# A change to a kernel

A Trainium2 kernel in Tile for eight cores. Each change is traced through the code before it is run; then its result is given, and at the end why.

## The inputs

From the reference program:

~~~python
kernel_name = 'mk_xattn_ffn_d1_seqx_r8_a82ac8'
~~~

The reference program's inputs, by name, type and shape, before any split over the cores:

~~~text
x: bfloat16 [4, 256, 512]
ctx_4096: bfloat16 [4, 1601, 512]
L0_xattn_Wq: bfloat16 [1536, 512]
L0_xattn_Wk: bfloat16 [384, 512]
L0_xattn_Wv: bfloat16 [384, 512]
L0_xattn_Wo: bfloat16 [512, 1536]
L0_ffn_W_gate: bfloat16 [512, 8]
L0_ffn_b_gate: bfloat16 [8]
L0_ffn_W_e: bfloat16 [8, 512, 512]
L0_ffn_b_e: bfloat16 [8, 512]
~~~

## The kernel

This version passes the check below.

~~~python
import concourse.bass as bass
import concourse.tile as tile
from concourse.masks import make_identity
from concourse import mybir
from concourse.libnrt import (
    TRN2_NUM_CORES_PER_NODE as NODE,
    PhysicalAddress,
    get_dma_mask_from_physical,
    logical_to_physical_core_id,
)
from concourse.kernels.custom_comms.operand import DstId, remote_transfer
BF = mybir.dt.bfloat16
F32 = mybir.dt.float32
U32 = mybir.dt.uint32
AF = mybir.ActivationFunctionType
ALU = mybir.AluOpType
ENG = mybir.EngineType
AX = mybir.AxisListType
D, S_CTX, NQ, HD = 512, 1601, 256, 96
NKEY = S_CTX + NQ
NT = 15
LAST = NKEY - 14 * 128
NE = 8
ALL = [list(range(8))]
def input_shard_spec():
    b = ("core_a", "core_b")
    return {"x": (b, None, None), "ctx_4096": (b, None, None)}
def ksz(t):
    return LAST if t == NT - 1 else 128
def kernel(tc, ins, outs):
    nc = tc.nc
    x, ctx = ins["x"], ins["ctx_4096"]
    wq, wk, wv, wo = (ins["L0_xattn_" + n] for n in ("Wq", "Wk", "Wv", "Wo"))
    wg, bg, we, be = (ins["L0_ffn_" + n] for n in ("W_gate", "b_gate", "W_e", "b_e"))
    out = outs[0]
    scale = 1.0 / (HD ** 0.5)
    with (
        tc.sbuf_pool(name="c", bufs=1) as cp,
        tc.sbuf_pool(name="w", bufs=2) as wp,
        tc.psum_pool(name="ps", bufs=1) as pp,
        tc.tile_pool(name="dr", bufs=1, space=bass.MemoryType.DRAM) as dp,
    ):
        def ps_s():
            return pp.tile([128, 2, 512], F32, name="ps_s", tag="s", bufs=3)
        def ps_m(dt=F32):
            return pp.tile([128, 2048 // mybir.dt.size(dt)], dt, name="ps_m", tag="m", bufs=2)
        ident = cp.tile([128, 128], BF, name="ident")
        make_identity(nc, ident[:])
        ones = cp.tile([1, 128], BF, name="ones")
        nc.vector.memset(ones[:], 1.0)
        nhalf = cp.tile([128, 1], F32, name="nhalf")
        nc.vector.memset(nhalf[:], -0.5)
        iota = cp.tile([128, NE], F32, name="iota")
        for e in range(NE):
            nc.gpsimd.memset(iota[:, e : e + 1], float(e))
        V = cp.tile([128, NT, 2, 98], BF, name="V")
        nc.gpsimd.memset(V[:, :, :, 96:97], 1.0)
        warm = cp.tile([1, 1], F32, name="warm")
        nc.vector.memset(warm[:], 0.0)
        nc.scalar.activation(warm[:], warm[:], AF.Exp)
        hT = cp.tile([128, 4, 1872], BF, name="hT")
        wkT = cp.tile([128, 4, 192], BF, name="wkT")
        wvT = cp.tile([128, 4, 192], BF, name="wvT")
        wqT = cp.tile([128, 2, 4, 384], BF, name="wqT")
        woT = cp.tile([128, 6, 512], BF, name="woT")
        xt = cp.tile([128, 2, 512], BF, name="xt")
        xo = cp.tile([128, 512], BF, name="xo")
        nc.scalar.dma_start(out=xt[:, 0, :], in_=x[0, 0:128, :])
        nc.scalar.dma_start(out=xt[:, 1, :], in_=x[0, 128:256, :])
        def tr_in(o, i_):
            nc.sync.dma_start_transpose(out=o, in_=i_)
        tr_in(hT[:, :, 0:512], ctx[0, 0:512, :])
        hb = nc.sync.partition_id() % 2
        hb_pe = nc.tensor.partition_id() % 2
        tr_in(wkT[:], wk[bass.ds(hb * 192, 192), :])
        tr_in(wqT[:, 0], wq[bass.ds(hb * 768, 384), :])
        tr_in(wvT[:], wv[bass.ds(hb * 192, 192), :])
        tr_in(hT[:, :, 512:1024], ctx[0, 512:1024, :])
        tr_in(wqT[:, 1], wq[bass.ds(hb * 768 + 384, 384), :])
        tr_in(hT[:, :, 1024:1600], ctx[0, 1024:1600, :])
        tr_in(woT[:], wo[:, bass.ds(hb * 768, 768)])
        wet = cp.tile([128, NE, 4, 512], BF, name="wet")
        nc.sync.dma_start(out=xo[:], in_=x[0, bass.ds(hb * 128, 128), :])
        for e in range(NE):
            nc.sync.dma_start(out=wet[:, e], in_=we[e].rearrange("(c p) h -> p c h", p=128))
        xn = cp.tile([128, 2, 512], BF, name="xn")
        xst = cp.tile([128, 2, 6], F32, name="xst")
        xmv = cp.tile([128, 2, 2], F32, name="xmv")
        xrs = cp.tile([128, 2, 2], F32, name="xrs")
        dpw = cp.tile([128, 2], F32, name="dpw")
        nc.gpsimd.memset(dpw[:], 1.0)
        nc.gpsimd.tensor_tensor(dpw[:, 1:2], dpw[:, 0:1], nhalf[:], op=ALU.pow)
        for i in range(2):
            nc.vector.bn_stats(xst[:, i, :], xt[:, i, :])
            nc.vector.bn_aggr(xmv[:, i, :], xst[:, i, :])
        nc.vector.tensor_scalar(xrs[:, 0, :], xmv[:, :, 1], 1e-5, None, op0=ALU.add)
        nc.gpsimd.tensor_tensor(xrs[:, 1, :], xrs[:, 0, :], nhalf[:].to_broadcast([128, 2]), op=ALU.pow)
        for i in range(2):
            nc.vector.tensor_scalar(xn[:, i, :], xt[:, i, :], xmv[:, i, 0:1], xrs[:, 1, i : i + 1], op0=ALU.subtract, op1=ALU.mult)
        with nc.allow_non_contiguous_dma(reason="one row"):
            nc.gpsimd.dma_start(
                out=hT[:, :, 1600:1601],
                in_=ctx[0, 1600:1601, :].rearrange("o (c p) -> p c o", p=128),
            )
        wgt = cp.tile([128, 4, NE], BF, name="wgt")
        bgt = cp.tile([1, NE], BF, name="bgt")
        bet = cp.tile([1, NE, 512], BF, name="bet")
        nc.gpsimd.dma_start(out=wgt[:], in_=wg[:, :].rearrange("(c p) e -> p c e", p=128))
        nc.gpsimd.dma_start(out=bgt[:], in_=bg[:].rearrange("(o e) -> o e", o=1))
        nc.gpsimd.dma_start(out=bet[:], in_=be[:, :].rearrange("(o e) h -> o e h", o=1))
        def ln_transpose():
            for i in range(2):
                pt = ps_m(BF)
                for c in range(4):
                    nc.tensor.transpose(pt[:, c * 128 : (c + 1) * 128], xn[:, i, c * 128 : (c + 1) * 128], ident[:])
                (nc.scalar.copy if i else nc.vector.tensor_copy)(
                    hT[:, :, S_CTX + i * 128 : S_CTX + (i + 1) * 128],
                    pt[:, 0:512].rearrange("p (c t) -> p c t", c=4),
                )
        KT = cp.tile([HD, 2, 1872], BF, name="KT")
        QT = cp.tile([HD, 2, 2, 4, 128], BF, name="QT")
        def kk(u, i):
            k0 = i * 512
            n = min(512, NKEY - k0)
            pst = ps_s()[0:HD, 0, 0:n]
            for c in range(4):
                nc.tensor.matmul(pst, wkT[:, c, u * HD : u * HD + HD], hT[:, c, k0 : k0 + n], start=(c == 0), stop=(c == 3))
            nc.vector.tensor_copy(KT[:, u, k0 : k0 + n], pst)
        def qq(u, half):
            pst = ps_s()[0:HD, 0, :]
            tok = S_CTX + 128 * (hb_pe if half else 1 - hb_pe)
            for a in range(4):
                for c in range(4):
                    nc.tensor.matmul(
                        pst[:, a * 128 : a * 128 + 128], wqT[:, u, c, a * HD : a * HD + HD], hT[:, c, bass.ds(tok, 128)],
                        start=(a == 0 and c == 0), stop=(c == 3), skip_group_check=True,
                    )
            nc.vector.tensor_copy(QT[:, u, half].rearrange("p a q -> p (a q)"), pst)
        def v_job(t, pst, col):
            n = ksz(t)
            for c in range(4):
                nc.tensor.matmul(
                    pst[0:n, col : col + 192], hT[:, c, t * 128 : t * 128 + n], wvT[:, c, :],
                    start=(c == 0 and col == 0), stop=(c == 3), skip_group_check=True,
                )
        def v_pair(r):
            pst = ps_s()[:, 0, :]
            ts_ = [t for t in (2 * r, 2 * r + 1) if t < NT]
            for k, t in enumerate(ts_):
                v_job(t, pst, k * 192)
            n = ksz(ts_[-1])
            nc.vector.tensor_copy(
                V[0:n, ts_[0] : ts_[-1] + 1, :, 0:96],
                pst[0:n, 0 : 192 * len(ts_)].rearrange("p (t u d) -> p t u d", t=len(ts_), u=2),
            )
        On = cp.tile([128, 2, 768], BF, name="On")
        OT = cp.tile([128, 2, 6, 128], BF, name="OT")
        def s_round(u, half, r):
            buf = ps_s()
            P = wp.tile([128, 2, 512], BF, name="P", tag="P", bufs=4)
            ts_ = [t for t in (2 * r, 2 * r + 1) if t < NT]
            for k, t in enumerate(ts_):
                nc.tensor.matmul(
                    buf[0 : ksz(t), k, :], KT[:, u, t * 128 : t * 128 + ksz(t)], QT[:, u, half], start=True, stop=True
                )
            n, m = ksz(ts_[-1]), len(ts_)
            nc.scalar.activation(P[0:n, 0:m, :], buf[0:n, 0:m, :], AF.Exp, scale=scale)
            return P
        def av(u, r, P, po):
            for k in range(2):
                t = 2 * r + k
                if t >= NT:
                    continue
                n = ksz(t)
                for a in range(4):
                    nc.tensor.matmul(
                        po[:, a * 97 : a * 97 + 97], P[0:n, k, a * 128 : (a + 1) * 128], V[0:n, t, u, 0:97],
                        start=(t == 0 and a == 0), stop=(t == NT - 1), skip_group_check=True,
                    )
        def o_norm_last(u, half, po):
            pv = po[:, 0:388].rearrange("p (a d) -> p a d", a=4)
            r = wp.tile([128, 4], F32, name="rl", tag="rl")
            nc.vector.reciprocal(r[:], pv[:, :, 96])
            nc.vector.tensor_tensor(
                On[:, half, u * 384 : u * 384 + 384].rearrange("p (a d) -> p a d", a=4),
                pv[:, :, 0:96], r[:].unsqueeze(2).to_broadcast([128, 4, 96]), op=ALU.mult,
            )
        def o_norm(u, half, po):
            pv = po[:, 0:388].rearrange("p (a d) -> p a d", a=4)
            l = pv[:, :, 96]
            r = wp.tile([128, 4, 3], F32, name="r", tag="r")
            nc.vector.tensor_scalar(r[:, :, 0], l, 1e-25, 1e25, op0=ALU.max, op1=ALU.min)
            nc.vector.tensor_tensor(r[:, :, 1], r[:, :, 0], l, op=ALU.is_equal)
            nc.vector.tensor_tensor(r[:, :, 0], r[:, :, 1], l, op=ALU.mult)
            nc.vector.reciprocal(r[:, :, 2], r[:, :, 0])
            nc.vector.tensor_tensor(
                On[:, half, u * 384 : u * 384 + 384].rearrange("p (a d) -> p a d", a=4),
                pv[:, :, 0:96], r[:, :, 2:3].to_broadcast([128, 4, 96]), op=ALU.mult,
            )
        def o_trans(u, half):
            pt = ps_m(BF)
            for j in range(3):
                nc.tensor.transpose(pt[:, j * 128 : (j + 1) * 128], On[:, half, u * 384 + j * 128 : u * 384 + (j + 1) * 128], ident[:])
            nc.vector.tensor_copy(OT[:, half, 3 * u : 3 * u + 3, :], pt[:, 0:384].rearrange("p (j q) -> p j q", j=3))
        def o_proj(half, py, js, first, last):
            for j in js:
                nc.tensor.matmul(py, OT[:, half, j, :], woT[:, j, :], start=(first and j == js[0]), stop=(last and j == js[-1]))
        recv = cp.tile([128, 2, 512], BF, name="recv")
        ypart = cp.tile([128, 2, 512], BF, name="ypart")
        def send(stream, shared, plan):
            with tc.collective(replica_groups=ALL, shared_outs=[shared], sems=1, stream=stream) as cc:
                for arm in tc.SwitchCoreId([ENG.Pool], n=4 * NODE):
                    phys = [logical_to_physical_core_id(lg, arm.node_id_4 & 1, trn_type="TRN2") for lg in range(NODE)]
                    me = phys.index(arm.pa.phys)
                    rank, base = me % 8, me - me % 8
                    to, src, dst, expect = plan(rank)
                    mask = get_dma_mask_from_physical(arm.pa.phys, phys[base + to])
                    pa = PhysicalAddress.from_phys(phys[base + to])
                    cc.remote_dma_fused([
                        remote_transfer(
                            dst_ids=[DstId(rid=pa.rid, pnc=pa.pnc)], dma_engine_mask=mask,
                            remote_sem=cc.sems[0].sem, src=src, dst=dst,
                        )
                    ])
                    n_inc = sum(
                        bin(get_dma_mask_from_physical(phys[base + f], arm.pa.phys)).count("1") for f in expect
                    )
                    if n_inc:
                        cc.wait_inc(cc.sems[0], n_inc, acquire=[shared])
        warm_t = cp.tile([128, 512], BF, name="warm_t")
        nc.vector.memset(warm_t[:], 0.0)
        def keep_warm(n, pst, cols=512):
            for _ in range(n):
                nc.tensor.matmul(pst[:, 0:cols], warm_t[:, 0:128], warm_t[:, 0:cols], start=True, stop=True, skip_group_check=True)
        order = tc.manual_schedule(engines={ENG.PE})
        order.__enter__()
        keep_warm(11, ps_m())
        kk(0, 0)
        ln_transpose()
        qq(0, 1)
        fill_s = {(0, r): [lambda r=r: v_pair(r + 1)] for r in range(7)}
        fill = {
            (0, 0): lambda: kk(0, 1), (0, 2): lambda: kk(0, 2), (0, 4): lambda: kk(0, 3), (0, 5): lambda: qq(0, 0),
            (1, 0): lambda: qq(1, 0), (1, 1): lambda: kk(1, 0), (1, 3): lambda: kk(1, 1), (1, 5): lambda: kk(1, 2),
            (1, 7): lambda: kk(1, 3), (2, 3): lambda: qq(1, 1),
        }
        passes = [(0, 1), (0, 0), (1, 0), (1, 1)]
        seq = [(p, i) for p in range(4) for i in range(8)]
        po = None
        late = {}
        def late_pass(p):
            u, half = passes[p]
            o_trans(u, half)
            if p == 2:
                py = ps_m()
                o_proj(half, py[:, 0:512], range(6), True, True)
                nc.vector.tensor_copy(ypart[:, 0, :], py[:, 0:512])
                nc.vector.tensor_tensor(ypart[:, 1, :], py[:, 0:512], ypart[:, 0, :], op=ALU.subtract)
                nc.gpsimd.tensor_copy(recv[:, 0, 0:1], woT[:, 5, 511:512])
                send("pair", recv[:], lambda r: (r ^ 1, ypart[:], recv[:], [r ^ 1]))
        P = {seq[0]: s_round(0, 1, 0)}
        v_pair(0)
        for k, (p, i) in enumerate(seq):
            u, half = passes[p]
            if k + 1 < len(seq):
                p2, i2 = seq[k + 1]
                P[p2, i2] = s_round(*passes[p2], i2)
            for f in fill_s.get((p, i), []):
                f()
            if i == 0:
                po = ps_m()
            if k == len(seq) - 1:
                py = [ps_s()[:, 0, 0:256], ps_m()[:, 0:256]]
                for h in range(2):
                    cs = slice(h * 256, h * 256 + 256)
                    nc.tensor.matmul(py[h], ident[:], xo[:, cs], start=True, stop=False)
                    for j in range(3):
                        nc.tensor.matmul(py[h], OT[:, 1, j, :], woT[:, j, cs], start=False, stop=False)
                    for q in range(2):
                        nc.tensor.matmul(py[h], ident[:], recv[:, q, cs], start=False, stop=False)
            av(u, i, P[p, i], po)
            if (p, i) in fill:
                fill[p, i]()
            if i == 1 and p > 0:
                late_pass(p - 1)
            if i == 7:
                (o_norm_last if p == 3 else o_norm)(u, half, po)
        x1 = cp.tile([128, 512], F32, name="x1")
        nc.gpsimd.tensor_copy(dpw[:, 1:2], recv[:, 0, 0:1])
        nc.gpsimd.tensor_tensor(dpw[:, 1:2], dpw[:, 0:1], nhalf[:], op=ALU.pow)
        xc = cp.tile([128, 512], F32, name="xc")
        xhl = cp.tile([128, 2, 512], BF, name="xhl")
        xT = cp.tile([128, 2, 4, 128], BF, name="xT")
        CH = [(0, 256, (2, 2, 2, 2)), (256, 128, (4, 4)), (384, 128, (4, 2, 2))]
        banks = [[], [], []]
        def bias(ch, tl):
            c0, w, per = CH[ch]
            k = len(banks[ch])
            e0, n = sum(per[:k]), per[k]
            banks[ch].append(tl[:, 0 : n * w])
            nc.tensor.matmul(banks[ch][k], ones[:], bet[:, e0 : e0 + n, c0 : c0 + w], start=True, stop=False)
        def ffn(ch, k):
            c0, w, per = CH[ch]
            e0, n = sum(per[:k]), per[k]
            for c in range(4):
                nc.tensor.matmul(
                    banks[ch][k], xT[:, 0, c, :], wet[:, e0 : e0 + n, c, c0 : c0 + w], start=False, stop=(c == 3),
                )
        sA, sB = ps_s(), ps_s()
        keep_warm(1, sA[:, 0, :])
        for k in range(2):
            bias(0, sA[:, k, :])
        o_trans(1, 1)
        for c0 in (0, 256):
            for j in range(3, 6):
                nc.tensor.matmul(py[c0 // 256], OT[:, 1, j, :], woT[:, j, c0 : c0 + 256], start=False, stop=(j == 5))
        st = wp.tile([128, 2, 6], F32, name="st2")
        mv = wp.tile([128, 2], F32, name="mv2")
        rs = wp.tile([128, 2], F32, name="rs2")
        for hf in range(2):
            nc.vector.bn_stats(st[:, hf, :], py[hf])
        nc.vector.bn_aggr(mv[:], st[:])
        nc.vector.tensor_scalar(rs[:, 1:2], mv[:, 1:2], 1e-5, None, op0=ALU.add)
        nc.gpsimd.tensor_tensor(rs[:, 0:1], rs[:, 1:2], nhalf[:], op=ALU.pow)
        for h in range(2):
            cs = slice(h * 256, h * 256 + 256)
            nc.vector.tensor_scalar(xc[:, cs], py[h], mv[:, 0:1], None, op0=ALU.subtract)
            nc.scalar.copy(x1[:, cs], py[h])
        keep_warm(5, sB[:, 0, :])
        for k in range(2):
            bias(0, sB[:, k, :])
        for c0 in (0, 256):
            nc.vector.tensor_scalar(xhl[:, 0, c0 : c0 + 256], xc[:, c0 : c0 + 256], rs[:, 0:1], None, op0=ALU.mult)
        def x_trans(k):
            pt = ps_m(BF)
            for c in range(4):
                nc.tensor.transpose(pt[:, c * 128 : (c + 1) * 128], xhl[:, k, c * 128 : (c + 1) * 128], ident[:])
            ptv = pt[:, 0:512].rearrange("p (c t) -> p c t", c=4)
            if k:
                nc.vector.tensor_copy(xT[:, k], ptv)
            else:
                nc.vector.tensor_copy(xT[:, k, 0:2], ptv[:, 0:2])
                nc.scalar.copy(xT[:, k, 2:4], ptv[:, 2:4])
        x_trans(0)
        nc.vector.scalar_tensor_tensor(
            xhl[:, 1, :], xc[:], rs[:, 0:1], xhl[:, 0, :], op0=ALU.mult, op1=ALU.subtract
        )
        sC = ps_s()
        for k in range(2):
            bias(1, sC[:, k, :])
        zt = {}
        def relu(ch, k):
            c0, w, per = CH[ch]
            for j in range(per[k]):
                e = sum(per[:k]) + j
                z = cp.tile([128, w], F32, name=f"z{ch}_{e}")
                zt[ch, e] = z
                nc.scalar.activation(z[:], banks[ch][k][:, j * w : (j + 1) * w], AF.Relu)
        ffn(0, 0)
        x_trans(1)
        ffn(0, 1)
        pg = ps_m()
        for k in range(2):
            for c in range(4):
                nc.tensor.matmul(pg[:, 0:NE], xT[:, k, c, :], wgt[:, c, :], start=(k == 0 and c == 0), stop=False)
        nc.tensor.matmul(pg[:, 0:NE], ones[:], bgt[:], start=False, stop=True)
        lg = cp.tile([128, NE], F32, name="lg")
        nc.vector.tensor_copy(lg[:], pg[:, 0:NE])
        mx = cp.tile([128, 8], F32, name="mx")
        ix = cp.tile([128, 8], U32, name="ix")
        ixf = cp.tile([128, 2], F32, name="ixf")
        msk = cp.tile([128, 2, NE], F32, name="msk")
        nc.vector.max(mx[:], lg[:])
        nc.vector.max_index(ix[:], mx[:], lg[:])
        nc.vector.tensor_copy(ixf[:], ix[:, 0:2])
        for k in range(2):
            nc.vector.tensor_scalar(msk[:, k, :], iota[:], ixf[:, k : k + 1], 0.5, op0=ALU.is_equal, op1=ALU.mult)
        nc.vector.tensor_tensor(msk[:, 0, :], msk[:, 0, :], msk[:, 1, :], op=ALU.add)
        for k in range(2):
            relu(0, k)
        ffn(0, 2)
        ffn(0, 3)
        for k in range(2, 4):
            relu(0, k)
        bias(2, ps_m())
        bias(2, ps_m())
        for k in range(2):
            ffn(1, k)
        for k in range(2):
            relu(1, k)
        bias(2, ps_s()[:, 0, :])
        for k in range(3):
            ffn(2, k)
            relu(2, k)
        everys = [cp.tile([128, 8, 256], BF, name=f"every{i}") for i in range(2)]
        for ev in everys:
            nc.gpsimd.memset(ev[:], 0.0)
        for ch, (c0, w, per) in enumerate(CH):
            A = cp.tile([128, w], F32, name=f"accA{ch}")
            B = cp.tile([128, w], F32, name=f"accB{ch}")
            yo = cp.tile([128, w], BF, name=f"yo{ch}")
            def add(o, e, acc):
                nc.vector.scalar_tensor_tensor(o[:], zt[ch, e][:], msk[:, 0, e : e + 1], acc, op0=ALU.mult, op1=ALU.add)
            add(A, 0, x1[:, c0 : c0 + w])
            nc.vector.tensor_scalar(B[:], zt[ch, 1][:], msk[:, 0, 1:2], None, op0=ALU.mult)
            for e in (2, 3, 4, 5):
                t = B if e % 2 else A
                add(t, e, t[:])
            nc.vector.tensor_tensor(A[:], A[:], B[:], op=ALU.add)
            add(A, 6, A[:])
            add(yo, 7, A[:])
            ev = everys[c0 // 256][:, :, c0 % 256 : c0 % 256 + w]
            nc.gpsimd.tensor_copy(ev[:, 0, 0:1], woT[:, 5, 511:512])
            send(f"out{ch}", ev, lambda r: (0, yo[:], ev[:, r, :], range(8) if r == 0 else []))
            if ch != 1:
                q0 = c0 // 256 * 256
                nc.sync.dma_start(
                    out=out[:, :, :].rearrange("b (h p) f -> p (b h) f", p=128)[:, :, q0 : q0 + 256],
                    in_=everys[c0 // 256][:],
                )
        order.__exit__(None, None, None)
~~~

## The check

Each version is built for the chip and then run in the instruction-level simulator with its race detector on. The run must end, and the outputs must be finite and agree with the reference within bounds. A version can fail by a data race, a semaphore race, a deadlock, NaN or inf, wrong values, a read of memory that it has not written, or a refusal by the build. The simulator fills memory that was never written with NaN and refuses most reads of bytes that still belong to an earlier tile. Tile gives a tile its slot at its first write; tiles of one tag take their slots in the order in which the code first writes them, while other ready work may be reordered; a deadlock over slots is found when the kernel is built. The race detector takes semaphore waits and drains, with what follows from them, as order. Queue order serves between TensorE's matmuls and transposes, except in the row-tile case below; on another engine it does not order a compute instruction's write after an earlier compute instruction's read, whatever the distance. It also counts as data races, when nothing orders them, two engines on one PSUM bank and 32-partition quadrant, reads included; two matmuls from different row tiles of one tiling mode into one bank and quadrant; and two Pool instructions in which different Q7 cores both read or both write the same 16 partitions, the cores being counted from each operand's start partition. A wait on an engine's compute instruction covers its earlier compute instructions. Most reads of SBUF or PSUM bytes last written under another tensor's name are refused, padding included.

## Change 1, to the kernel above

~~~diff
--- before.py
+++ after.py
@@ -240,9 +240,9 @@
         qq(0, 1)
         fill_s = {(0, r): [lambda r=r: v_pair(r + 1)] for r in range(7)}
         fill = {
-            (0, 0): lambda: kk(0, 1), (0, 2): lambda: kk(0, 2), (0, 4): lambda: kk(0, 3), (0, 5): lambda: qq(0, 0),
-            (1, 0): lambda: qq(1, 0), (1, 1): lambda: kk(1, 0), (1, 3): lambda: kk(1, 1), (1, 5): lambda: kk(1, 2),
-            (1, 7): lambda: kk(1, 3), (2, 3): lambda: qq(1, 1),
+            (0, 1): lambda: kk(0, 2), (0, 3): lambda: kk(0, 3), (0, 4): lambda: qq(0, 0),
+            (1, 2): lambda: qq(1, 0), (1, 4): lambda: kk(1, 0), (1, 6): lambda: kk(1, 1),
+            (2, 0): lambda: kk(1, 2), (2, 2): lambda: kk(1, 3), (2, 4): lambda: qq(1, 1),
         }
         passes = [(0, 1), (0, 0), (1, 0), (1, 1)]
         seq = [(p, i) for p in range(4) for i in range(8)]
@@ -258,15 +258,21 @@
                 nc.vector.tensor_tensor(ypart[:, 1, :], py[:, 0:512], ypart[:, 0, :], op=ALU.subtract)
                 nc.gpsimd.tensor_copy(recv[:, 0, 0:1], woT[:, 5, 511:512])
                 send("pair", recv[:], lambda r: (r ^ 1, ypart[:], recv[:], [r ^ 1]))
-        P = {seq[0]: s_round(0, 1, 0)}
+        P = {}
+        def s_next(k):
+            if k < len(seq):
+                P[seq[k]] = s_round(*passes[seq[k][0]], seq[k][1])
+        s_next(0)
         v_pair(0)
+        s_next(1)
+        kk(0, 1)
         for k, (p, i) in enumerate(seq):
             u, half = passes[p]
-            if k + 1 < len(seq):
-                p2, i2 = seq[k + 1]
-                P[p2, i2] = s_round(*passes[p2], i2)
+            s_next(k + 2)
             for f in fill_s.get((p, i), []):
                 f()
+            if (p, i) in fill:
+                fill[p, i]()
             if i == 0:
                 po = ps_m()
             if k == len(seq) - 1:
@@ -279,8 +285,6 @@
                     for q in range(2):
                         nc.tensor.matmul(py[h], ident[:], recv[:, q, cs], start=False, stop=False)
             av(u, i, P[p, i], po)
-            if (p, i) in fill:
-                fill[p, i]()
             if i == 1 and p > 0:
                 late_pass(p - 1)
             if i == 7:
~~~

### Trace

1. The hunks in order.
 - Hunk 1 rewrites the `fill` table. `kk(0,1)` leaves it, and the other `kk`/`qq` jobs move to other (pass, round) keys. These touch `KT`, `QT` and PSUM tag "s" (3 slots of two banks).
 - Hunk 2 replaces the one-ahead issue of `s_round` by `s_next`, two rounds ahead. It puts `s_next(1)` and `kk(0, 1)` before the loop and moves the `fill` call ahead of the `po` allocation and `av`. These touch tag "s", tag "P" (4 slots), `KT`, `QT` and the order of first writes against tag "m".
 - Hunk 3 removes the old `fill` call after `av`.

2. Is every fill job still present exactly once? The old table had kk(0,1), kk(0,2), kk(0,3), qq(0,0), qq(1,0), kk(1,0..3), qq(1,1), which is ten jobs. The new table holds kk(0,2), kk(0,3), qq(0,0), qq(1,0), kk(1,0), kk(1,1), kk(1,2), kk(1,3), qq(1,1), which is nine, plus the standalone `kk(0, 1)`. kk(0,0) and qq(0,1) remain ahead of the loop. No job is lost or doubled.

3. Does each score round come after its keys in program order? Tile tracks a read against earlier-written accesses, so a reader placed ahead of its writer would read unwritten `KT`. `s_round(u, half, r)` reads `KT[:, u, t*128 ...]` for t = 2r, 2r+1, that is columns 256r to 256r+255. `kk(u, i)` writes 512i to 512i+511, so round r needs kk(u, r//2).
 - Rounds 0 and 1 of pass 0 are issued before the loop, and kk(0,0) precedes both.
 - k=0 issues round 2, and `kk(0, 1)` was written just above the loop. k=1 issues round 3, which needs the same chunk; then fill (0,1) writes kk(0,2).
 - k=2 issues round 4, which needs kk(0,2), present since k=1. k=3 issues round 5, then fill (0,3) writes kk(0,3). k=4 issues round 6 and k=5 issues round 7; both need kk(0,3), present.
 Round 7 reads t=14 only, with 65 keys up to column 1857. kk(0,3) writes n = min(512, 1857-1536) = 321 columns, which ends at 1857. Pass 0 closes.

4. Passes 1 to 3, with `QT`. k=6 issues pass 1 round 0 with (u,half) = (0,0), so it needs `QT[:, 0, 0]` from qq(0,0). That is filled at (0,4), k=4, two trips earlier. The keys of u=0 are complete.
 k=14, which is (1,6), issues pass 2 round 0 with (1,0). qq(1,0) ran at (1,2) and kk(1,0) at (1,4). In the same trip, after the score, kk(1,1) is filled. k=15 issues round 1 on kk(1,0). k=16 issues round 2, needing kk(1,1) from k=14; then kk(1,2) is filled. k=18 issues round 4, needing kk(1,2) from k=16; then kk(1,3) is filled. k=20 issues round 6, needing kk(1,3) from k=18; then qq(1,1) is filled. k=22 issues pass 3 round 0, needing `QT[:, 1, 1]` from k=20.
 In every case the writer precedes the reader.

5. Do the moved jobs find their inputs? `kk(0, 1)` reads `hT` columns 512 to 1023, loaded by `tr_in(hT[:, :, 512:1024], ...)`. kk(0,3) also reads column 1600 from the Pool DMA and 1601 onward from `ln_transpose`. All of these stand before the schedule loop. `qq` reads `wqT[:, u]` and the token columns from `ln_transpose`. Moving a job earlier among PE instructions only moves waits, since the loads depend on nothing from PE.

6. Values: av(u, r) needs `V` for tiles 2r and 2r+1. v_pair(0) precedes the loop, and at (0,r) `fill_s` writes v_pair(r+1) before `av` of round r. So av of round r+1 finds its pair written one trip earlier, and the last, v_pair(7), comes at k=6. This is unchanged by the diff.

7. Tag "P" with 4 slots. At trip k, `s_next(k + 2)` makes the activation first-write P(k+2). Live then are P(k) and P(k+1), whose `av` is still ahead. Their count plus the new one is 3. P(k+2) takes the slot released by P(k-2), read by av(k-2), which stands two trips earlier on PE. At k=2: P(0) to P(3) occupy four slots and P(4) needs P(0), released by av at k=0. For its slot, Exp(k+2) therefore waits only on PE work before s(k+2). Closed by `bufs=4`.

8. Tag "s" with 3 slots: can PE block on a slot that only later PE work would free? Each such tile is released by an ACT or DVE read. Scores are read by `nc.scalar.activation(P[...])`, and `kk`, `qq`, `v_pair` by `nc.vector.tensor_copy`.
 First trips: s0, v0, s1 fill the slots; kk(0,1) takes s0's after exp 0; s2 takes v0's after its copy; v_pair(1) takes s1's after exp 1. No release needs a later PE instruction, because exp's own slot need (step 7) points to an earlier `av`. The DVE copies write `KT`, `QT` or `V` regions that nothing earlier still reads. No cycle forms.

9. Does moving fill ahead of `po = ps_m()` upset tag "m"? Fill jobs use tag "s" only. In a pass the "m" order stays po, then late_pass's `pt` at i==1, and `py` for p==2. At k=24 po(3) takes one slot, at k=25 `pt` takes the other, then `py` reuses `pt`'s after the OT copy. At k=31 `ps_m()` for py[1] takes the slot freed after the `ypart` operations. This sequence is the same as before the change.

10. The last trips. k=30 and k=31 call `s_next` with 32 and 33, and `if k < len(seq)` skips them. Round 31 is issued at k=29. At k=31 `py[0]` takes an "s" slot whose earlier tile has been read by an activation. `sA` and `sB` take the other two, and `py[0]` stays live until its DVE/ACT reads. `sC` then waits for one slot: the next in order is `py[0]`'s, released by `x1` and `xc`, whose reads depend on work ahead of `sC`. The score tiles need no later release.

11. PSUM accumulation and collisions. `po` has its own bank, opened by `start=(t == 0 and a == 0)`. The jobs now placed ahead of `av` use tag "s" banks, so no `first_mm` of theirs clears bits in `po`'s bank; the Trainium skill's PSUM page limits that clearing to the bank × quadrants written. Two live tiles never share a bank. A reused bank passes from one matmul group to the next through the reader's wait, so engines stay apart.

12. Names: `s_round` binds a local `P`, `av` has a parameter `P`, and `s_next` writes the kernel's dictionary `P`, defined ahead of it. `P[p, i]` uses the same tuple as `seq[k]`. Each key exists before use: at k, `s_next(k)` was called two trips earlier or ahead of the loop.

13. The pair exchange: `send("pair", ...)` is still issued at k=25 and `recv` is read at k=31. The local `ypart` depends on OT from passes 1 and 2, all earlier PE work, so PE's wait at k=31 does not hold back its own sender. No semaphore line is altered.

14. Weighing. Arithmetic is identical job by job. The riskiest new accesses are the score reads two rounds ahead, tightest at k=0 (`kk(0, 1)` just above) and at k=22 on `QT[:, 1, 1]`. They are closed by the standalone `kk(0, 1)` line and by the `(2, 4): lambda: qq(1, 1)` entry. Slot pressure is closed by `bufs=4` on "P" and by releases that depend only on earlier PE work. The forecast is that the version passes.

Verdict before the run: it passes the check (chance of passing: 92 in 100).

### Result

The version passed the check.

## Why change 1 passed

A near version read memory that it had not written, or went out of bounds:

~~~text
concourse.bass_interp.WorkerFailure: Worker process crashed during simulation: 1 (exit code 1), 2 (exit code 1), 3 (exit code 1), 4 (exit code 1), 5 (exit code 1), 6 (exit code 1), 7 (exit code 1), 8 (exit code 1)
Worker 1 raised RuntimeError: Attempt to read data for sbuf tensor KT_181 (id: 28) accessed memory that's uninitialized
(The other workers' errors are in this exception's `raised`, and on stderr.)
~~~

From that version to this one:

~~~diff
--- before.py
+++ after.py
@@ -241,7 +241,7 @@
         fill_s = {(0, r): [lambda r=r: v_pair(r + 1)] for r in range(7)}
         fill = {
-            (0, 0): lambda: kk(0, 1), (0, 2): lambda: kk(0, 2), (0, 4): lambda: kk(0, 3), (0, 5): lambda: qq(0, 0),
-            (1, 0): lambda: qq(1, 0), (1, 1): lambda: kk(1, 0), (1, 3): lambda: kk(1, 1), (1, 5): lambda: kk(1, 2),
-            (1, 7): lambda: kk(1, 3), (2, 3): lambda: qq(1, 1),
+            (0, 1): lambda: kk(0, 2), (0, 3): lambda: kk(0, 3), (0, 4): lambda: qq(0, 0),
+            (1, 2): lambda: qq(1, 0), (1, 4): lambda: kk(1, 0), (1, 6): lambda: kk(1, 1),
+            (2, 0): lambda: kk(1, 2), (2, 2): lambda: kk(1, 3), (2, 4): lambda: qq(1, 1),
         }
         passes = [(0, 1), (0, 0), (1, 0), (1, 1)]
@@ -266,4 +266,5 @@
         v_pair(0)
         s_next(1)
+        kk(0, 1)
         for k, (p, i) in enumerate(seq):
             u, half = passes[p]
@@ -271,4 +272,6 @@
             for f in fill_s.get((p, i), []):
                 f()
+            if (p, i) in fill:
+                fill[p, i]()
             if i == 0:
                 po = ps_m()
@@ -283,6 +286,4 @@
                         nc.tensor.matmul(py[h], ident[:], recv[:, q, cs], start=False, stop=False)
             av(u, i, P[p, i], po)
-            if (p, i) in fill:
-                fill[p, i]()
             if i == 1 and p > 0:
                 late_pass(p - 1)
~~~

The weak place is the first pass. `s_next(k + 2)` issues scores two rounds ahead, and score round r of that pass reads `KT` columns 256r to 256r+255 (round 7 stops at column 1856), so it needs `kk(0, r//2)`. Tile takes dependences from the order of the code, so the writer must stand before the reader.

- Round 2 is issued at k=0. The line `kk(0, 1)` above the loop writes columns 512 to 1023 before it.
- Round 4 is issued at k=2 and round 6 at k=4. The entries `(0, 1): lambda: kk(0, 2)` and `(0, 3): lambda: kk(0, 3)` run one trip earlier each.

The near version kept `(0, 0): lambda: kk(0, 1)`, `(0, 2): lambda: kk(0, 2)` and `(0, 4): lambda: kk(0, 3)`. It ran them after `av`, so after the score of the same trip. Its rounds 2, 4 and 6 therefore read `KT` chunks that no instruction had yet written.

The message names the tensor, `KT_181` "accessed memory that's uninitialized", but no reader. Only `s_round` reads `KT`, and the first such read in the code is that of round 2 at k=0. In the near version the keys and queries of passes 1 to 3 were already early enough. The rule, that a read of unwritten memory such as this one of `KT` is refused, comes from the check and the message.

On a chip. No chip run of this version is shown, and a pass in the simulator leaves that open.

The trace in hindsight. The forecast was right. Step 3 decided it, by setting each score round against the `kk` job that writes its columns. Step 14 is false in "tightest at k=0 (`kk(0, 1)` just above) and at k=22": `qq(1, 1)` runs at k=20, two trips before k=22, while `kk(0, 2)` at k=1 and `kk(0, 3)` at k=3 precede their readers at k=2 and k=4 by one trip. So the list omits two closer places, which step 3 itself covers. The pass settles the slot doubts of steps 7 to 10 for the build and the simulator.

To carry over. When a software pipeline is made to run further ahead, recheck for each consumer trip that the job filling its operand stands earlier in the code, starting with the first rounds, where the producers were scheduled just in time for the old distance.
